# A change to a kernel

A Trainium2 kernel in raw Bass. Each change is traced through the code before it is run; then its result is given, and at the end why.

## The inputs

From the reference program:

~~~python
kernel_name = 'mk_decoder_preln_d1_seqx_r8_6ef2df'
~~~

The reference program's inputs, by name, type and shape:

~~~text
x: float32 [8, 256, 128]
ctx_1024: float32 [8, 1601, 128]
mask_Bx1x1xS2_ff0: float32 [8, 1, 1, 1601]
L0_attn_Wq: float32 [128, 128]
L0_attn_Wk: float32 [128, 128]
L0_attn_Wv: float32 [128, 128]
L0_attn_Wo: float32 [128, 128]
L0_attn_rel_emb: float32 [32, 16]
L0_xattn_cq_w: float32 [128, 128]
L0_xattn_cq_b: float32 [128]
L0_xattn_ck_w: float32 [128, 128]
L0_xattn_ck_b: float32 [128]
L0_xattn_cv_w: float32 [128, 128]
L0_xattn_cv_b: float32 [128]
L0_xattn_co_w: float32 [128, 128]
L0_xattn_co_b: float32 [128]
L0_xattn_co_g: float32 [128]
L0_xattn_co_be: float32 [128]
L0_xattn_sq_w: float32 [128, 128]
L0_xattn_sq_b: float32 [128]
L0_xattn_sk_w: float32 [128, 128]
L0_xattn_sk_b: float32 [128]
L0_xattn_sv_w: float32 [128, 128]
L0_xattn_sv_b: float32 [128]
L0_xattn_so_w: float32 [128, 128]
L0_xattn_so_b: float32 [128]
L0_xattn_so_g: float32 [128]
L0_xattn_so_be: float32 [128]
L0_xattn_fi_w: float32 [128, 512]
L0_xattn_fi_b: float32 [512]
L0_xattn_fo_w: float32 [512, 128]
L0_xattn_fo_b: float32 [128]
L0_xattn_fo_g: float32 [128]
L0_xattn_fo_be: float32 [128]
L0_ffn_w_gate: float32 [128, 8]
L0_ffn_w_gate_up: float32 [8, 128, 1024]
L0_ffn_w_down: float32 [8, 512, 128]
~~~

## The kernel

This version passes the check below. Parts that the changes do not touch are left out, as marked.

~~~python
import numpy as np
import concourse.bass as bass
from concourse import mybir
from contextlib import ExitStack
F32 = mybir.dt.float32
BF16 = mybir.dt.bfloat16
U32 = mybir.dt.uint32
ALU = mybir.AluOpType
ACT = mybir.ActivationFunctionType
AX = mybir.AxisListType
B, S, D = 8, 256, 128
H, HD = 16, 8
NCTX = 1601
TOK = B * S
NT = TOK // 128
QT = S // 128
# ... lines 17 to 24 stand in the diff
E = 8
EPS = 1e-5
NBUCKET = 32
NREL = 2 * S - 1
BW = S + 128
CTX_TILES = (NCTX + 127) // 128
LAST_BATCH = B - 1
# ... lines 32 to 36 left out
def head_selector():
    sel = np.zeros((128, 2 * (HD + 1)), np.float32)
    for c in range(4):
        for r in range(HD + 1):
            sel[32 * c + r, (HD + 1) * (c % 2) + r] = 1.0
    return sel
class Build:
    def __init__(self, nc, ins, out):
        self.nc, self.ins, self.out = nc, ins, out
        self.stack = ExitStack()
        self.names = 0
        self.sems = []
    def sb(self, name, shape, dt=F32, stack=None):
        self.names += 1
        return (stack or self.stack).enter_context(self.nc.sbuf_tensor(f"{name}_{self.names}", shape, dt))
    def sem(self, name, stack):
        self.names += 1
        if not self.sems:
            stack.callback(self.clear)
        self.sems.append(self.nc.alloc_semaphore(f"{name}_{self.names}"))
        return self.sems[-1]
# ... lines 58 to 61 left out
def allocate(k):
# ... lines 63 to 66 left out
    k.XT = k.sb("XT", [128, TOK])
    k.WQK = k.sb("WQK", [128, 6, D])
    k.WVO = k.sb("WVO", [128, 6, D])
    k.FI = k.sb("FI", [128, FF])
    k.FO = k.sb("FO", [128, FT, D])
    k.ROWS = k.sb("ROWS", [128, 11, D])
    k.COLS = k.sb("COLS", [128, 12])
    k.ID = k.sb("ID", [128, 128])
    k.IDB = k.sb("IDB", [128, 128], BF16)
    k.FLIP = k.sb("FLIP", [128, 128], BF16)
    k.SEL = k.sb("SEL", [128, 2 * (HD + 1)])
# ... lines 78 to 82 left out
    k.RING = [bank[:, :] for bank in k.BANK]
    k.PO, k.PX = k.BANK[6], k.BANK[7]
    def dram(name, shape, dt):
        return nc.dram_tensor(name, shape, dt, kind="Internal")
    k.dU = dram("bias_keys", [3, H, NREL], BF16)
# ... lines 88 to 94 stand in the diff
COL = {"cq": 0, "ck": 1, "sq": 2, "sk": 3, "fi": 4}
# ... lines 96 to 101 stand in the diff
        raw = k.sb("raw", [128, 4, D], stack=st)
# ... lines 103 to 140 stand in the diff
            for dst, src in loads:
                sp.dma_start(dst, src).then_inc(loaded, 16)
# ... lines 143 to 170 stand in the diff
            nc.vector.tensor_copy(prow[0:1, 4:8, :], brow[0:1, 4:8, :]).then_inc(dve, 1)
            v.wait_ge(table, 1)
            nc.vector.tensor_copy(f[:, :], k.RING[0][0:H, 0:NREL]).then_inc(dve, 1)
            v.wait_ge(dve, 7)
            nc.vector.tensor_copy(fu[:, 0, :], f[:, :]).then_inc(dve, 1)
            v.wait_ge(dve, 8)
            nc.vector.tensor_tensor(f[:, :], f[:, :], fu[:, 0, :], ALU.subtract).then_inc(dve, 1)
# ... lines 178 to 182 left out
            nc.vector.tensor_copy(fv[:, :], k.RING[1][0:H, 0:NREL]).then_inc(dve, 1)
            v.wait_ge(w_t, 1)
            for i in range(4):
                src = k.RING[2][:, 128 * i:128 * (i + 1)]
# ... lines 187 to 192 left out
            for c in (COL["cq"], COL["sq"]):
                nc.vector.tensor_scalar(k.COLS[:, 8 + c:9 + c], k.RING[3][:, c:c + 1], SCALE, None, ALU.mult)
        @block.tensor
        def _(pe):
            pe.wait_ge(loaded, n_loads)
            for i in range(2):
# ... lines 199 to 209 stand in the diff
    nc = k.nc
    with ExitStack() as st:
        stats = k.sem("stats", st)
        meanvar = k.sem("meanvar", st)
# ... lines 214 to 218 left out
        block = st.enter_context(nc.Block())
        @block.vector
        def _(v):
            for t in range(NT):
                nc.vector.bn_stats(k.STAT[:, t, :], src[:, t, :]).then_inc(stats, 1)
            for t in range(NT):
                v.wait_ge(stats, t + 1)
                nc.vector.bn_aggr(k.MV[:, t, :], k.STAT[:, t, :]).then_inc(meanvar, 1)
            v.wait_ge(meanvar, NT)
            nc.vector.tensor_scalar(k.RSTD[:, :], k.MV[:, :, 1], EPS, None, ALU.add).then_inc(eps_added, 1)
            v.wait_ge(rstd, 1)
            for t in range(NT):
                nc.vector.tensor_scalar(dst[:, t, :], src[:, t, :], k.MV[:, t, 0:1], k.RSTD[:, t:t + 1],
                                        ALU.subtract, ALU.mult).then_inc(normed, 1)
        @block.gpsimd
        def _(pl):
            pl.wait_ge(eps_added, 1)
            nc.gpsimd.tensor_tensor(k.RSTD[:, :], k.RSTD[:, :], k.HALF[:, :], ALU.pow).then_inc(rstd, 1)
        @block.tensor
        def _(pe):
            for g in range(NT // 4):
                pe.wait_ge(normed, 4 * (g + 1))
                for j in range(4):
                    last = nc.tensor.transpose(k.RING[g][:, 128 * j:128 * (j + 1)], dst[:, 4 * g + j, :], k.ID[:, :])
                last.then_inc(turned, 1)
        @block.scalar
        def _(act):
            for g in range(NT // 4):
                act.wait_ge(turned, g + 1)
                nc.scalar.activation(k.XT[:, 512 * g:512 * (g + 1)], k.RING[g], ACT.Copy)
def split_parts(eng, ns, sem, base, parts, x):
    ns.tensor_copy(parts[0], x).then_inc(sem, 1)
    eng.wait_ge(sem, base + 1)
    ns.tensor_tensor(x, x, parts[0], ALU.subtract).then_inc(sem, 1)
    eng.wait_ge(sem, base + 2)
    ns.tensor_copy(parts[1], x).then_inc(sem, 1)
    eng.wait_ge(sem, base + 3)
    ns.tensor_tensor(parts[2], x, parts[1], ALU.subtract).then_inc(sem, 1)
# ... lines 257 to 281 stand in the diff
                    t = 4 * g + j
                    last = nc.tensor.matmul(k.RING[g][:, 128 * j:128 * (j + 1)], k.XT[:, 128 * t:128 * (t + 1)],
                                            k.WVO[:, wq, :], start=True, stop=True)
                last.then_inc(v_ready, 1)
        @block.scalar
# ... lines 287 to 304 stand in the diff
                if bv is None:
                    nc.vector.tensor_copy(k.VN[:, 4 * g:4 * g + 4, :], src)
# ... lines 307 to 344 stand in the diff
        flipped = [t[:, :, :].bitcast(BF16).rearrange("p t d -> p (t d)")[:, 0:H // 2 * BW] for t in (k.Y, k.CA)]
        loaded, turned, taken = k.sem("loaded", st), k.sem("turned", st), k.sem("taken", st)
        out = k.UQ[:, :, :].rearrange("p h c -> p (h c)")
        pieces = [(half, a) for half in range(2) for a in range(0, H // 2 * BW, 512)]
        block = st.enter_context(nc.Block())
        @block.sync
        def _(sp):
            for half in range(2):
                src = bass.AP(tensor=k.dV.ap().tensor, offset=half * H // 2 * NREL,
                              ap=[[1, 128], [NREL, H // 2], [1, BW]])
                sp.dma_start(flipped[half].rearrange("p (h c) -> p h c", h=H // 2), src).then_inc(loaded, 16)
            for a in range(3):
                src = bass.AP(tensor=k.dU.ap().tensor, offset=a * H * NREL, ap=[[1, 128], [NREL, H], [1, BW]])
                sp.dma_start(k.U[:, a, :, :], src).then_inc(loaded, 16)
            sp.wait_ge(loaded, 80)
        @block.tensor
        def _(pe):
            pe.wait_ge(loaded, 80)
            for i, (half, a) in enumerate(pieces):
                if i >= 2:
                    pe.wait_ge(taken, i - 1)
                nc.tensor.matmul(k.RING[i % 2], k.FLIP[:, :], flipped[half][:, a:a + 512], start=True, stop=True).then_inc(turned, 1)
        @block.scalar
        def _(act):
            for i, (half, a) in enumerate(pieces):
                act.wait_ge(turned, i + 1)
                o = half * (H // 2 * BW) + a
                nc.scalar.copy(out[:, o:o + 512], k.RING[i % 2]).then_inc(taken, 1)
# ... lines 373 to 376 left out
def cross_plan(p):
    T, G, LEAD = CTX_TILES, 4 * QT * 2, 3
# ... lines 379 to 394 left out
def phase_attention(k, name):
    nc = k.nc
    cross, bias = name == "C", name == "A"
    T = CTX_TILES if cross else QT
    N = NCTX if cross else S
    rows = [min(128, N - 128 * t) for t in range(T)]
    CW = (NCTX + 3) // 4
    chunks = [(c * CW, min(CW, N - c * CW)) for c in range(4)]
    grains = ([(s, qt, a, w) for s in range(2) for qt in range(QT) for a, w in chunks]
              if cross else [(s, None, 0, N) for s in range(2)])
    G = len(grains)
    NV = (T + 1) // 2
    NP = 8 if cross else 4
    GRAIN_BANKS, SCORE_BANKS, PM = (k.BANK[0:3], k.BANK[3:6], k.PX) if cross else (k.BANK[0:2], k.BANK[3:6], k.BANK[2])
# ... lines 409 to 415 stand in the diff
        PT = k.sb("PT", [128, NP, 2 * S], stack=st) if cross else k.XT[:, :].rearrange("p (r n) -> p r n", r=NP)
        OT = k.sb("OT", [128, 2, S], stack=st)
        MG = k.sb("MG", [128, 4, 4, 4], stack=st)
        MN = k.sb("MN", [128, 4, 4], stack=st)
        MP = k.sb("MP", [128, 4, 4, 3], BF16, stack=st)
# ... lines 421 to 424 left out
        if cross:
            CN = k.sb("CN", [128, T, D], stack=st)
            CT = k.sb("CT", [128, T * 128], stack=st)
            KF = k.sb("KF", [128, 2, CW], stack=st)
            KPARTS = k.sb("KPARTS", [128, 3, N], BF16, stack=st)
        def sem(n):
            return k.sem(n, st)
        m_ready, m_read = sem("m_ready"), sem("m_read")
# ... lines 433 to 438 stand in the diff
            ctx_in, ctx_turned, ctx_t_taken = sem("ctx_in"), sem("ctx_turned"), sem("ctx_t_taken")
            k_made, k_taken, k_split, k_stored = sem("k_made"), sem("k_taken"), sem("k_split"), sem("k_stored")
            v_made, v_taken = sem("v_made"), sem("v_taken")
            kp_in = [sem(f"kp_in{p}") for p in range(PAIRS)]
        block = st.enter_context(nc.Block())
        def units(b, p, per, extra=0):
            return b * (PAIRS * per) + (p * per + extra)
        def shift(b, p, by):
            return (b, p + by) if p + by < PAIRS else (b + 1, p + by - PAIRS)
        def plan(b, p, last):
            items = []
# ... lines 450 to 468 left out
        def _(pe):
# ... lines 470 to 476 left out
            def keys(p, b, a, n):
                if cross:
                    return k.KP[:, p, a:a + n]
                return k.KP[:, p, bass.ds(b * S + a, n)]
            def grain(b, p, g):
                s, qt, a, w = grains[g]
# ... lines 483 to 488 stand in the diff
                    last = nc.tensor.matmul(bank[:, 0:w], k.QP[:, p, s, bass.ds(b * S + 128 * qt, 128)],
                                            keys(p, b, a, w), start=True, stop=True)
                else:
                    for qt in range(QT):
                        last = nc.tensor.matmul(bank[:, S * qt:S * (qt + 1)],
                                                k.QP[:, p, s, bass.ds(b * S + 128 * qt, 128)],
                                                keys(p, b, 0, S), start=True, stop=True)
                last.then_inc(m_ready, 1)
            def score_tile(b, p, t):
                if t == 0:
                    pe.wait_ge(m_rows, units(b, p, 1, 1))
                slot, ago = ring_slot(p * T + t, 3, PAIRS * T)
                bank = SCORE_BANKS[slot]
                pe.wait_ge(exp_done, units(b, p, T, t - ago + 1 + EXP0))
# ... lines 503 to 510 left out
                last.then_inc(s_ready, 1)
            def values(b, p, i):
                tiles = [t for t in (2 * i, 2 * i + 1) if t < T]
                pe.wait_ge(exp_done, units(b, p, T, tiles[-1] + 1 + EXP0))
                if i == 0:
                    pe.wait_ge(o_read, units(b, p, 1, ONE))
                    pe.wait_ge(vp_ready, units(b, p, 1, 1))
# ... lines 518 to 524 left out
            def max_rows(b, p):
                pe.wait_ge(max_split, units(b, p, 4, 4 + SPLIT0))
# ... lines 527 to 531 left out
            def head_sums(b, p):
                pe.wait_ge(o_read, units(b, p, 1, 1 + ONE))
# ... lines 534 to 538 left out
            def prepare(b, what, i):
                done = b * 4 + (i + 1)
                if what == "T":
                    if i == 0:
                        pe.wait_ge(ctx_in, b * 32 + 32)
# ... lines 544 to 547 left out
                    last.then_inc(ctx_turned, 1)
# ... lines 549 to 553 left out
                    nc.tensor.matmul(k.PX[:, 0:w], k.WQK[:, WQ["C"] + 1, :], CT[:, a:a + w],
                                     start=True, stop=True).then_inc(k_made, 1)
# ... lines 556 to 580 left out
        def _(act):
# ... lines 582 to 623 left out
        def _(v):
# ... lines 625 to 658 left out
            def divide(b, p):
# ... lines 660 to 663 left out
                v.wait_ge(rec_done, units(b, p, 1, 1))
# ... lines 665 to 668 left out
            def take_values(b, i, first=False):
                v.wait_ge(v_made, b * 4 + (i + 1))
                if not first:
                    v.wait_ge(vp_ready, b * PAIRS)
# ... lines 673 to 676 left out
                last.then_inc(v_taken, 1)
# ... lines 678 to 692 left out
        def _(pl):
            pl.sem_inc(max_split, SPLIT0)
            if cross:
                pl.sem_inc(k_split, SPLIT0 - 4)
# ... lines 697 to 703 left out
            def split_maxima(b, p):
                pl.wait_ge(neg_ready, units(b, p, 1, 1))
                pl.wait_ge(m_turned, units(b, p, 1, MT0 - 3))
                x, parts = MN[:, p % 4, :], [MP[:, p % 4, :, a] for a in range(3)]
                copy(parts[0], x).then_inc(max_split, 1)
                pl.wait_ge(max_split, units(b, p, 4, 1 + SPLIT0))
                nc.gpsimd.tensor_tensor(x, x, parts[0], ALU.subtract).then_inc(max_split, 1)
                pl.wait_ge(max_split, units(b, p, 4, 2 + SPLIT0))
                copy(parts[1], x).then_inc(max_split, 1)
                pl.wait_ge(max_split, units(b, p, 4, 3 + SPLIT0))
                nc.gpsimd.tensor_tensor(parts[2], x, parts[1], ALU.subtract).then_inc(max_split, 1)
            def split_keys(b, i):
                pl.wait_ge(k_taken, b * 4 + (i + 1))
                a, w = chunks[i]
                x, parts, done = KF[:, i % 2, 0:w], [KPARTS[:, j, a:a + w] for j in range(3)], SPLIT0 - 4 + 4 * i
                copy(parts[0], x).then_inc(k_split, 1)
                pl.wait_ge(k_split, b * 16 + (done + 1))
                nc.gpsimd.tensor_tensor(x, x, parts[0], ALU.subtract).then_inc(k_split, 1)
                pl.wait_ge(k_split, b * 16 + (done + 2))
                copy(parts[1], x).then_inc(k_split, 1)
                pl.wait_ge(k_split, b * 16 + (done + 3))
                nc.gpsimd.tensor_tensor(parts[2], x, parts[1], ALU.subtract).then_inc(k_split, 1)
            def place_values(b, p):
# ... lines 727 to 729 left out
                else:
                    src = k.VN[:, bass.ds(b * QT, QT), 16 * p:16 * (p + 1)].rearrange("p t (s c) -> p t s c", s=2)
                    nc.gpsimd.tensor_copy(VP[:, p, :, :, 0:HD], src).then_inc(vp_ready, 1)
            def step(b, p, last):
                if p == PAIRS - 2 and not last:
                    if cross:
                        pl.wait_ge(v_taken, b * 4 + 8)
                    pl.wait_ge(pv_done, units(b, PAIRS - 2, NV, NV + PV0))
                    for slot in range(PAIRS - 1):
                        place_values(b + 1, slot)
                if p == PAIRS - 1 and not last:
                    pl.wait_ge(pv_done, units(b, PAIRS - 1, NV, NV + PV0))
                    place_values(b + 1, PAIRS - 1)
# ... lines 743 to 749 stand in the diff
            pl.wait_ge(vp_cleared, 2)
            for what, i in first_rounds:
                if what == "K":
                    split_keys(0, i)
            if cross:
                pl.wait_ge(v_taken, 4)
# ... lines 756 to 799 stand in the diff
        CT = k.sb("CT", [128, 2, 512], stack=st)
        GE = k.sb("GE", [128, 2, FT, 512], stack=st) if ffn else None
        HS = k.sb("HS", [128, NT, D], stack=st)
        SQ = k.sb("SQ", [128, NT], stack=st)
# ... lines 804 to 808 left out
        block = st.enter_context(nc.Block())
        @block.tensor
        def _(pe):
# ... lines 812 to 826 left out
            def project(g):
                if g >= 2:
                    pe.wait_ge(added, g - 1)
                pe.wait_ge(ca_taken, (g + 1) * (FT if ffn else 1))
# ... lines 831 to 852 left out
        def _(act):
            for g in range(NG):
                if ffn:
                    if g >= 2:
                        act.wait_ge(projected, g - 1)
                    for f in range(FT):
                        i = FT * g + f
                        act.wait_ge(ca_turned, i + 1)
                        nc.scalar.activation(GE[:, g % 2, f, :], k.RING[i % 4], ACT.Gelu,
                                             bias=k.COLS[:, COL["fi"] + f:COL["fi"] + f + 1]).then_inc(ca_taken, 1)
                else:
                    act.wait_ge(ca_turned, g + 1)
                    if g >= 2:
                        act.wait_ge(projected, g - 1)
                    nc.scalar.copy(CT[:, g % 2, :], k.RING[g % 2]).then_inc(ca_taken, 1)
            if gain is not None:
                for g in range(NG):
                    act.wait_ge(turned, g + 1)
                    nc.scalar.copy(k.XT[:, 512 * g:512 * (g + 1)], k.RING[g])
        @block.vector
        def _(v):
# ... lines 874 to 887 left out
            if gain is not None:
# ... lines 889 to 894 left out
                for g in range(NG):
                    four = slice(4 * g, 4 * g + 4)
                    for t in range(4 * g, 4 * g + 4):
                        nc.vector.tensor_scalar(HS[:, t, :], HS[:, t, :], k.MV[:, t, 0:1], k.RSTD[:, t:t + 1],
                                                ALU.subtract, ALU.mult).then_inc(normed, 1)
# ... lines 900 to 911 left out
        def _(pl):
            if gain is not None:
                pl.wait_ge(eps_added, 1)
                nc.gpsimd.tensor_tensor(k.RSTD[:, :], k.RSTD[:, :], k.HALF[:, :], ALU.pow).then_inc(rstd, 1)
def phase_experts(k):
    nc = k.nc
    CH = 4
    with ExitStack() as st:
        WG = k.sb("WG", [128, E], stack=st)
# ... lines 921 to 932 left out
        AC = k.sb("AC", [128, 2, FT, 512], stack=st)
        small_in, w_in = k.sem("small_in", st), [k.sem("w_in0", st), k.sem("w_in1", st)]
        logits, step, exp_done = k.sem("logits", st), k.sem("gate_step", st), k.sem("exp_done", st)
        g_made, u_made, silu_done, act_done = (k.sem(n, st) for n in ("g_made", "u_made", "silu_done", "act_done"))
# ... lines 937 to 948 stand in the diff
                sp.dma_start(WD[:, slot, :, :],
                             dn[bass.ds(e * FF, FF), :].rearrange("(f p) n -> p f n", p=128)).then_inc(w_in[slot], 16)
            load(0, 0)
            load(1, 1)
            with sp.Fori(0, E // 2 - 1) as i:
                for slot in range(2):
                    sp.wait_ge(down, i * (2 * CH) + CH * (slot + 1))
                    load(i * 2 + (slot + 2), slot)
            sp.wait_ge(added, E * CH + Z)
            sp.dma_start(k.out.rearrange("b (q p) d -> p (b q) d", p=128), k.X[:, :, :]).then_inc(out_done, 16)
            sp.wait_ge(out_done, 16)
        @block.tensor
        def _(pe):
            pe.wait_ge(small_in, 32)
# ... lines 963 to 966 left out
            def up(e, slot, c):
                for f in range(FT):
# ... lines 969 to 973 left out
                    nc.tensor.matmul(k.RING[2 + f % 2], WU[:, slot, FF + 128 * f:FF + 128 * (f + 1)],
                                     k.XT[:, 512 * c:512 * (c + 1)], start=True, stop=True).then_inc(u_made, 1)
            def down_products(e, slot, c):
                pe.wait_ge(act_done, e * PER + (c * FT + FT + Z))
# ... lines 978 to 995 left out
        def _(act):
            act.sem_inc(silu_done, Z)
            act.wait_ge(step, 2)
            nc.scalar.activation(LG[:, :, :], LG[:, :, :], ACT.Exp).then_inc(exp_done, 1)
            with act.Fori(0, E) as e:
                for c in range(CH):
                    for f in range(FT):
                        i = e * PER + (c * FT + f)
                        act.wait_ge(g_made, i + 1)
                        act.wait_ge(act_done, i - 3 + Z)
                        nc.scalar.activation(SI[:, f, :], k.RING[f % 2], ACT.Silu).then_inc(silu_done, 1)
        @block.vector
        def _(v):
# ... lines 1009 to 1011 left out
            def then(ins):
                n[0] += 1
                ins.then_inc(step, 1)
# ... lines 1015 to 1031 left out
            v.wait_ge(small_in, 32)
# ... lines 1033 to 1058 left out
                for c in range(CH):
                    if c + 1 < CH:
                        multiply(e, c + 1)
                    accumulate(e, c)
def program(nc, ins, out):
# ... lines 1064 to 1074 stand in the diff
                k.U = k.sb("U", [128, 3, H, BW], BF16, stack=bias)
                k.UQ = k.sb("UQ", [128, H, BW], BF16, stack=bias)
                phase_load_bias(k)
                phase_attention(k, "A")
            phase_output(k, 1, None, k.X, None, None)
            phase_norm(k, k.X, k.Y)
            phase_projections(k, "C", 8 + COL["cq"], None, None, keys=False)
            phase_attention(k, "C")
            phase_output(k, 3, ROW["co_b"], k.Y, ROW["co_g"], ROW["co_be"])
            phase_projections(k, "S", 8 + COL["sq"], COL["sk"], ROW["sv_b"], keys=True)
            phase_attention(k, "S")
            phase_output(k, 5, ROW["so_b"], k.Y, ROW["so_g"], ROW["so_be"])
# ... lines 1087 to 1110 stand in the diff
        ins[name] = nc.dram_tensor(f"in_{name}", a.shape, _mybir.dt.from_np(a.dtype), kind="ExternalInput").ap()
    out = nc.dram_tensor("out", (B, S, D), F32, kind="ExternalOutput").ap()
    program(nc, ins, out)
    r = _run(nc, [arrays], core_ids=[0])
    return r.results[0]["out"]
~~~

## The check

Each version is built for the chip and then run in the instruction-level simulator with its race detector on. The run must end, and the outputs must be finite and agree with the reference within bounds. A version can fail by a data race, a semaphore race, a deadlock, NaN or inf, wrong values, a read of memory that it has not written, or a refusal by the build. The simulator fills memory that was never written with NaN and refuses most reads of bytes that still belong to an earlier tile.

## Change 1, to the kernel above

~~~diff
--- before.py
+++ after.py
@@ -17,8 +17,10 @@
 PAIRS = H // 2
 TERMS_Q = (0, 0, 0, 1, 1, 2)
 TERMS_K = (0, 1, 2, 0, 1, 0)
-HROWS = 8 * len(TERMS_Q)
-ROW_M, ROW_MASK = 2 * HROWS, 2 * HROWS + 3
+TROWS = 2 * HD
+ROW_M, ROW_MASK = TROWS * len(TERMS_Q), TROWS * len(TERMS_Q) + 3
+K_RUNS = ((0, 3), (3 * TROWS, 2), (5 * TROWS, 1))
+ONES = float(np.array([0x3F803F80], np.uint32).view(np.float32)[0])
 SCALE = float(HD) ** -0.5
 FF = 512
 FT = FF // 128
@@ -88,7 +90,7 @@
     k.dV = dram("bias_queries", [H, NREL], BF16)
     k.dQ = [dram(f"q_parts{i}", [3, 2, HD, PAIRS, TOK], BF16) for i in range(3)]
     k.dK = [dram(f"k_parts{i}", [3, 2, HD, PAIRS, TOK], BF16) for i in range(3)]
-    k.dC = dram("ctx_k_parts", [B, 2, 3, HD, PAIRS, NCTX], BF16)
+    k.dC = dram("ctx_k_parts", [B, 3, 2, HD, PAIRS, NCTX], BF16)
     k.dMask = dram("mask_parts", [B, 3, NCTX], BF16)
 ROW = {n: i for i, n in enumerate(["cv_b", "co_b", "co_g", "co_be", "sv_b", "so_b", "so_g", "so_be",
                                    "fo_b", "fo_g", "fo_be"])}
@@ -96,6 +98,8 @@
 WQ = {"A": 0, "C": 2, "S": 4}
 def permuted(ap):
     return ap.rearrange("a (p s d) -> a s d p", p=PAIRS, s=2)
+def zeros(k, shape):
+    return bass.AP(tensor=k.ins["zeros"].tensor, offset=0, ap=[[0, n] for n in shape] + [[1, TOK // 2]])
 def phase_setup(k):
     nc, I = k.nc, k.ins
     with ExitStack() as st:
@@ -103,38 +107,30 @@
         qk = k.sb("qk", [128, 4, D], stack=st)
         brow = k.sb("brow", [1, 8, D], stack=st)
         prow = k.sb("prow", [1, 8, D], stack=st)
-        flip = k.sb("flip", [128, 128], stack=st)
+        const = k.sb("const", [128, 256 + k.SEL.shape[1]], stack=st)
         emb = k.sb("emb", [NBUCKET, H], stack=st)
         hot = k.sb("hot", [NBUCKET, 2, NREL], stack=st)
         f = k.sb("f", [H, NREL], stack=st)
         fu = k.sb("fu", [H, 3, NREL], BF16, stack=st)
         fv = k.sb("fv", [H, NREL], BF16, stack=st)
-        mask = k.sb("mask", [B, NCTX], stack=st)
-        mparts = k.sb("mparts", [B, 3, NCTX], BF16, stack=st)
         loaded = k.sem("loaded", st)
         w_t = k.sem("weights_transposed", st)
         bias_t = k.sem("bias_columns", st)
         table = k.sem("bias_table", st)
         table_read = k.sem("table_read", st)
         dve = k.sem("dve_step", st)
-        pool = k.sem("pool_step", st)
+        filled = k.sem("filled", st)
         stored = k.sem("stored", st)
-        n_loads = 0
         block = st.enter_context(nc.Block())
         loads = [(k.X[:, :, :], I["x"].rearrange("b (q p) d -> p (b q) d", p=128)),
-                 (k.ID[:, :], I["ident"]), (flip[:, :], I["flip"]), (k.SEL[:, :], I["sel"]), (emb[:, :], I["L0_attn_rel_emb"]),
-                 (hot[:, 0, :], I["hot_falling"]), (hot[:, 1, :], I["hot_rising"]),
-                 (mask[:, :], I["mask_Bx1x1xS2_ff0"].rearrange("b x y n -> (b x y) n")),
-                 (k.FI[:, :], I["L0_xattn_fi_w"]),
-                 (k.FO[:, :, :], I["L0_xattn_fo_w"].rearrange("(f p) n -> p f n", p=128))]
-        loads += [(raw[:, i, :], I[f"L0_attn_W{n}"]) for i, n in enumerate("qkvo")]
-        loads += [(qk[:, i, :], I[f"L0_xattn_{n}_w"]) for i, n in enumerate(["cq", "ck", "sq", "sk"])]
-        loads += [(k.WVO[:, i, :], I[f"L0_xattn_{n}_w"]) for i, n in ((2, "cv"), (3, "co"), (4, "sv"), (5, "so"))]
-        loads += [(brow[0:1, i, :], I[f"L0_xattn_{n}_b"].rearrange("(a n) -> a n", a=1))
-                  for i, n in enumerate(["cq", "ck", "sq", "sk"])]
-        loads += [(brow[0:1, 4:8, :], I["L0_xattn_fi_b"].rearrange("(a f n) -> a f n", a=1, f=FT))]
-        loads += [(k.ROWS[:, i, :], I[f"L0_xattn_{n}"].rearrange("(a n) -> a n", a=1).broadcast_to([128, D]))
-                  for n, i in ROW.items()]
+                 (const[:, :], I["constants"]), (raw[:, :, :], I["attention_w"].rearrange("w p n -> p w n")),
+                 (qk[:, :, :], I["qk_w"].rearrange("w p n -> p w n")),
+                 (brow[0:1, :, :], I["column_b"].unsqueeze(0)), (emb[:, :], I["rel_emb"]),
+                 (hot[:, :, :], I["hot"]),
+                 (k.WVO[:, 2:6, :], I["vo_w"].rearrange("w p n -> p w n")),
+                 (k.FI[:, :], I["fi_w"]),
+                 (k.FO[:, :, :], I["fo_w"].rearrange("(f p) n -> p f n", p=128)),
+                 (k.ROWS[:, :, :], I["row_vectors"].unsqueeze(0).broadcast_to([128, len(ROW), D]))]
         n_loads = 16 * len(loads)
         @block.sync
         def _(sp):
@@ -143,28 +139,28 @@
             sp.wait_ge(dve, 11)
             sp.dma_start(k.dU.ap().rearrange("a h n -> h a n"), fu[:, :, :]).then_inc(stored, 16)
             sp.dma_start(k.dV.ap(), fv[:, :]).then_inc(stored, 16)
-            sp.wait_ge(pool, 4)
-            sp.dma_start(k.dMask.ap(), mparts[:, :, :]).then_inc(stored, 16)
+            sp.wait_ge(filled, 3)
+            sp.dma_start(k.QP[ROW_M:ROW_M + 3, :, :, :].rearrange("r p s n -> r (p s) n").bitcast(F32),
+                         zeros(k, [3, 2 * PAIRS])).then_inc(stored, 16)
             sp.wait_ge(stored, 48)
         @block.gpsimd
         def _(pl):
-            pl.wait_ge(loaded, n_loads)
-            nc.gpsimd.tensor_copy(mparts[:, 0, :], mask[:, :]).then_inc(pool, 1)
-            pl.wait_ge(pool, 1)
-            nc.gpsimd.tensor_tensor(mask[:, :], mask[:, :], mparts[:, 0, :], ALU.subtract).then_inc(pool, 1)
-            pl.wait_ge(pool, 2)
-            nc.gpsimd.tensor_copy(mparts[:, 1, :], mask[:, :]).then_inc(pool, 1)
-            pl.wait_ge(pool, 3)
-            nc.gpsimd.tensor_tensor(mparts[:, 2, :], mask[:, :], mparts[:, 1, :], ALU.subtract).then_inc(pool, 1)
+            nc.gpsimd.memset(k.QP[96:128, :, :, :].bitcast(F32), ONES).then_inc(filled, 1)
+            nc.gpsimd.memset(k.KP[96:128, :, :].bitcast(F32), 0.0).then_inc(filled, 1)
+            pl.wait_ge(filled, 2)
+            nc.gpsimd.memset(k.KP[96:99, :, :].bitcast(F32), ONES).then_inc(filled, 1)
         @block.vector
         def _(v):
             nc.vector.memset(k.HALF[:, :], -0.5)
+            nc.vector.memset(k.QP[0:96, :, :, :].bitcast(F32), 0.0)
             v.wait_ge(loaded, n_loads)
+            nc.vector.tensor_copy(k.ID[:, :], const[:, 0:128])
+            nc.vector.tensor_copy(k.SEL[:, :], const[:, 256:])
             for i in range(4):
                 nc.vector.tensor_copy(k.WQK[:, 2 + i, :].rearrange("a (s d p) -> a s d p", s=2, d=HD),
                                       permuted(qk[:, i, :])).then_inc(dve, 1)
-            nc.vector.tensor_copy(k.FLIP[:, :], flip[:, :])
-            nc.vector.tensor_copy(k.IDB[:, :], k.ID[:, :]).then_inc(dve, 1)
+            nc.vector.tensor_copy(k.FLIP[:, :], const[:, 128:256])
+            nc.vector.tensor_copy(k.IDB[:, :], const[:, 0:128]).then_inc(dve, 1)
             for i in range(4):
                 last = nc.vector.tensor_copy(prow[0:1, i, :].rearrange("a (s d p) -> a s d p", s=2, d=HD),
                                              permuted(brow[0:1, i, :]))
@@ -199,11 +195,11 @@
                 nc.tensor.matmul(k.RING[i][0:H, 0:NREL], emb[:, :], hot[:, i, :],
                                  start=True, stop=True).then_inc(table, 1)
             for i in range(4):
-                last = nc.tensor.transpose(k.RING[2][:, 128 * i:128 * (i + 1)], raw[:, i, :], k.ID[:, :])
+                last = nc.tensor.transpose(k.RING[2][:, 128 * i:128 * (i + 1)], raw[:, i, :], const[:, 0:128])
             last.then_inc(w_t, 1)
             pe.wait_ge(dve, 6)
             for i in range(8):
-                last = nc.tensor.matmul(k.RING[3][:, i:i + 1], prow[0:1, i, :], k.ID[0:1, 0:1],
+                last = nc.tensor.matmul(k.RING[3][:, i:i + 1], prow[0:1, i, :], const[0:1, 0:1],
                                         start=True, stop=True)
             last.then_inc(bias_t, 1)
 def phase_norm(k, src, dst, then_transpose=True):
@@ -257,25 +253,26 @@
 def phase_projections(k, name, bq, bk, bv, keys):
     nc = k.nc
     wq, n = WQ[name], {"A": 0, "C": 1, "S": 2}[name]
-    items = [("q", c) for c in range(4)] + ([("k", c) for c in range(4)] if keys else [])
+    items = [(what, c) for c in range(4) for what in ("qk" if keys else "q")]
     with ExitStack() as st:
-        xf = k.sb("xf", [128, 2, 512], stack=st)
+        xf = k.sb("xf", [128, 4, 512], stack=st)
         parts = k.sb("parts", [128, 2, 3, TOK], BF16, stack=st)
+        mask = k.sb("mask", [B, NCTX], stack=st) if name == "C" else None
+        mparts = k.sb("mparts", [B, 3, NCTX], BF16, stack=st) if name == "C" else None
         projected = k.sem("projected", st)
         copied = k.sem("copied", st)
-        split = k.sem("split", st)
+        split = [k.sem("split_even", st), k.sem("split_odd", st)]
         v_ready = k.sem("v_ready", st)
-        cleared = k.sem("cleared", st)
         stored = k.sem("stored", st)
-        loaded = k.sem("loaded", st)
-        v_taken = k.sem("v_taken", st)
+        mask_in = k.sem("mask_in", st)
+        mask_split = k.sem("mask_split", st)
         block = st.enter_context(nc.Block())
         @block.tensor
         def _(pe):
             for i, (what, c) in enumerate(items):
-                if i >= 2:
-                    pe.wait_ge(copied, i - 1)
-                nc.tensor.matmul(k.RING[4 + i % 2], k.WQK[:, wq + (what == "k"), :], k.XT[:, 512 * c:512 * (c + 1)],
+                if i >= 4:
+                    pe.wait_ge(copied, i - 3)
+                nc.tensor.matmul(k.RING[4 + i % 4], k.WQK[:, wq + (what == "k"), :], k.XT[:, 512 * c:512 * (c + 1)],
                                  start=True, stop=True).then_inc(projected, 1)
             for g in range(NT // 4 if keys else 0):
                 for j in range(4):
@@ -287,18 +284,21 @@
         def _(act):
             for i, (what, c) in enumerate(items):
                 act.wait_ge(projected, i + 1)
-                if i >= 2:
-                    act.wait_ge(split, 4 * (i - 1))
+                if i >= 4:
+                    act.wait_ge(split[i % 2], 4 * (i // 2 - 1))
                 bias = (bq if what == "q" else bk)
-                nc.scalar.activation(xf[:, i % 2, :], k.RING[4 + i % 2], ACT.Identity,
+                nc.scalar.activation(xf[:, i % 4, :], k.RING[4 + i % 4], ACT.Identity,
                                      bias=k.COLS[:, bias:bias + 1] if bias is not None else 0.0,
                                      scale=SCALE if what == "q" else 1.0).then_inc(copied, 1)
+        def split_items(eng, ns, odd):
+            for i, (what, c) in enumerate(items):
+                if i % 2 == odd:
+                    eng.wait_ge(copied, i + 1)
+                    split_parts(eng, ns, split[odd], 4 * (i // 2),
+                                [parts[:, int(what == "k"), a, 512 * c:512 * (c + 1)] for a in range(3)], xf[:, i % 4, :])
         @block.vector
         def _(v):
-            for i, (what, c) in enumerate(items):
-                v.wait_ge(copied, i + 1)
-                split_parts(v, nc.vector, split, 4 * i,
-                            [parts[:, int(what == "k"), a, 512 * c:512 * (c + 1)] for a in range(3)], xf[:, i % 2, :])
+            split_items(v, nc.vector, 0)
             for g in range(NT // 4 if keys else 0):
                 v.wait_ge(v_ready, g + 1)
                 src = k.RING[g].rearrange("p (t d) -> p t d", t=4)
@@ -307,38 +307,35 @@
                 else:
                     nc.vector.tensor_tensor(k.VN[:, 4 * g:4 * g + 4, :], src,
                                             k.ROWS[:, bv:bv + 1, :].broadcast_to([128, 4, D]), ALU.add)
+            if name == "C":
+                v.wait_ge(mask_in, 16)
+                split_parts(v, nc.vector, mask_split, 0, [mparts[:, a, :] for a in range(3)], mask[:, :])
         @block.gpsimd
         def _(pl):
-            if name == "A":
-                nc.gpsimd.memset(k.QP[0:96, :, :, :], 0.0).then_inc(cleared, 1)
-                nc.gpsimd.memset(k.QP[96:128, :, :, :], 1.0).then_inc(cleared, 1)
-                pl.wait_ge(cleared, 2)
-            nc.gpsimd.memset(k.QP[96:99, :, :, :], 0.0).then_inc(cleared, 1)
-            if name != "C":
-                nc.gpsimd.memset(k.KP[96:128, :, :], 0.0).then_inc(cleared, 1)
-                pl.wait_ge(cleared, 4 if name == "A" else 2)
-                nc.gpsimd.memset(k.KP[96:99, :, :], 1.0)
+            split_items(pl, nc.gpsimd, 1)
         @block.sync
         def _(sp):
+            if name == "C":
+                sp.dma_start(mask[:, :], k.ins["mask"].rearrange("b x y n -> (b x y) n")).then_inc(mask_in, 16)
             made = 0
-            sides = [("q", k.dQ[n], k.QP)] + ([("k", k.dK[n], k.KP)] if keys else [])
-            for j, (what, dram, _) in enumerate(sides):
-                sp.wait_ge(split, 16 * (j + 1))
-                for a in range(3):
-                    sp.dma_start(dram.ap()[a].rearrange("s d p n -> (s d p) n"), parts[:, j, a, :]).then_inc(stored, 16)
-                sp.wait_ge(stored, 48 * (j + 1))
-                if what == "q" and name == "A":
-                    sp.wait_ge(cleared, 2)
-                for s in range(2):
-                    for t in range(len(TERMS_Q)):
-                        r = HROWS * s + HD * t
-                        if what == "q":
-                            dst, part = k.QP[r:r + HD, :, s, :], TERMS_Q[t]
-                        else:
-                            dst, part = k.KP[r:r + HD, :, :], TERMS_K[t]
-                        sp.dma_start(dst, dram.ap()[part, s]).then_inc(loaded, 16)
-                        made += 1
-            sp.wait_ge(loaded, 16 * made)
+            if name != "A":
+                sp.dma_start(k.QP[ROW_M:ROW_M + 3, :, :, :].rearrange("r p s n -> r (p s) n").bitcast(F32),
+                         zeros(k, [3, 2 * PAIRS])).then_inc(stored, 16)
+                made += 1
+            if name == "S":
+                sp.dma_start(k.KP[ROW_MASK:ROW_MASK + 3, :, :].bitcast(F32), zeros(k, [3, PAIRS])).then_inc(stored, 16)
+                made += 1
+            for i, (what, c) in enumerate(items):
+                sp.wait_ge(split[i % 2], 4 * (i // 2 + 1))
+                dram = (k.dQ if what == "q" else k.dK)[n].ap().rearrange("a s d p n -> (s d p) a n")
+                sp.dma_start(dram[:, :, 512 * c:512 * (c + 1)],
+                             parts[:, int(what == "k"), :, 512 * c:512 * (c + 1)]).then_inc(stored, 16)
+                made += 1
+            if name == "C":
+                sp.wait_ge(mask_split, 4)
+                sp.dma_start(k.dMask.ap(), mparts[:, :, :]).then_inc(stored, 16)
+                made += 1
+            sp.wait_ge(stored, 16 * made)
 def phase_load_bias(k):
     nc = k.nc
     with ExitStack() as st:
@@ -409,7 +406,8 @@
     NG = len(GRAIN_BANKS)
     EARLY = 3 if cross else 5
     fours = [list(range(t, min(t + 4, T))) for t in range(0, T, 4)]
-    LOADS = 7
+    LOADS = len(K_RUNS) + 1
+    QK_LOADS = 2 * len(TERMS_Q) + (0 if cross else len(K_RUNS))
     EXP0, PV0, READ0, ONE, SPLIT0, MT0 = 8, 8, 8, 1, 16, 4
     with ExitStack() as st:
         VP = k.sb("VP", [128, PAIRS, T, 2, HD + 1], stack=st)
@@ -433,6 +431,7 @@
         neg_ready, max_split, m_turned, m_rows = sem("neg_ready"), sem("max_split"), sem("m_turned"), sem("m_rows")
         s_ready, exp_done, pv_done = sem("s_ready"), sem("exp_done"), sem("pv_done")
         o_read, sums_turned, rec_done, sums_done = sem("o_read"), sem("sums_turned"), sem("rec_done"), sem("sums_done")
+        qk_in = sem("qk_in")
         vp_ready, psum_cleared, vp_cleared = sem("vp_ready"), sem("psum_cleared"), sem("vp_cleared")
         vn_cleared = sem("vn_cleared")
         if cross:
@@ -483,6 +482,8 @@
                 slot, ago = ring_slot(p * G + g, NG, PAIRS * G)
                 bank = GRAIN_BANKS[slot]
                 pe.wait_ge(m_read, units(b, p, G, g - ago + 1 + READ0))
+                if p == 0 and g == 0:
+                    pe.wait_ge(qk_in, b * (16 * QK_LOADS) + 16 * QK_LOADS)
                 if cross:
                     if g == 0:
                         pe.wait_ge(kp_in[p], b * (16 * LOADS) + 16 * LOADS)
@@ -743,7 +744,7 @@
                 for what, i, ub, up in plan(b, p, last):
                     if what == "K":
                         if i == 0:
-                            pl.wait_ge(k_stored, b * 96 + 96)
+                            pl.wait_ge(k_stored, b * 48 + 48)
                         split_keys(ub, i)
                     elif what == "neg":
                         split_maxima(ub, up)
@@ -756,44 +757,58 @@
             for slot in range(PAIRS):
                 place_values(0, slot)
             all_steps(pl, step)
-        if cross:
-            @block.sync
-            def _(sp):
-                ctx = k.ins["ctx_1024"].rearrange("b n d -> (b n) d")
-                dC = k.dC.ap().rearrange("b s a d p n -> (b s a d) p n")
-                dM = k.dMask.ap().rearrange("b a n -> (b a) n")
-                full = NCTX // 128
-                def load_context(b):
-                    sp.dma_start(CN[:, 0:full, :], ctx[bass.ds(b * NCTX, full * 128), :]
-                                 .rearrange("(t p) d -> p t d", p=128)).then_inc(ctx_in, 16)
-                    sp.dma_start(CN[0:rows[full], full, :],
-                                 ctx[bass.ds(b * NCTX + full * 128, rows[full]), :]).then_inc(ctx_in, 16)
-                def store_parts(b):
-                    sp.wait_ge(k_split, b * 16 + (16 + SPLIT0 - 4))
+        @block.sync
+        def _(sp):
+            which = {"A": 0, "C": 1, "S": 2}[name]
+            dQ, dK = (d[which].ap().rearrange("a s d p n -> (a s d) p n") for d in (k.dQ, k.dK))
+            def load_batch(b):
+                tokens = bass.ds(b * S, S)
+                if not cross:
+                    for r, parts in K_RUNS:
+                        sp.dma_start(k.KP[r:r + TROWS * parts, :, tokens],
+                                     dK[0:TROWS * parts, :, tokens]).then_inc(qk_in, 16)
+                for t, part in enumerate(TERMS_Q):
                     for s in range(2):
-                        for a in range(3):
-                            r = (s * 3 + a) * HD
-                            sp.dma_start(dC[bass.ds(b * 48 + r, HD), :, :].rearrange("d p n -> (d p) n"),
-                                         KPARTS[64 * s:64 * (s + 1), a, :]).then_inc(k_stored, 16)
-                    sp.wait_ge(k_stored, b * 96 + 96)
-                def load_keys(b, p):
-                    for s in range(2):
-                        for t, parts in ((0, 3), (3, 2), (5, 1)):
-                            r = HROWS * s + HD * t
-                            sp.dma_start(k.KP[r:r + HD * parts, p, 0:N],
-                                         dC[bass.ds(b * 48 + 24 * s, HD * parts), p, :]).then_inc(kp_in[p], 16)
-                    sp.dma_start(k.KP[ROW_MASK:ROW_MASK + 3, p, 0:N], dM[bass.ds(b * 3, 3), :]).then_inc(kp_in[p], 16)
-                load_context(0)
-                store_parts(0)
+                        r, src = TROWS * t + HD * s, TROWS * part + HD * s
+                        sp.dma_start(k.QP[r:r + HD, :, s, tokens], dQ[src:src + HD, :, tokens]).then_inc(qk_in, 16)
+            if not cross:
+                with sp.Fori(0, B) as b:
+                    load_batch(b)
+                return
+            ctx = k.ins["ctx"].rearrange("b n d -> (b n) d")
+            dC = k.dC.ap().rearrange("b a s d p n -> (b a s d) p n")
+            dM = k.dMask.ap().rearrange("b a n -> (b a) n")
+            full = NCTX // 128
+            per_batch = 3 * TROWS
+            def load_context(b):
+                sp.dma_start(CN[:, 0:full, :], ctx[bass.ds(b * NCTX, full * 128), :]
+                             .rearrange("(t p) d -> p t d", p=128)).then_inc(ctx_in, 16)
+                sp.dma_start(CN[0:rows[full], full, :],
+                             ctx[bass.ds(b * NCTX + full * 128, rows[full]), :]).then_inc(ctx_in, 16)
+            def store_parts(b):
+                sp.wait_ge(k_split, b * 16 + (16 + SPLIT0 - 4))
+                for a in range(3):
+                    sp.dma_start(dC[bass.ds(b * per_batch + TROWS * a, TROWS), :, :].rearrange("r p n -> (r p) n"),
+                                 KPARTS[:, a, :]).then_inc(k_stored, 16)
+                sp.wait_ge(k_stored, b * 48 + 48)
+            def load_keys(b, p):
+                for r, parts in K_RUNS:
+                    sp.dma_start(k.KP[r:r + TROWS * parts, p, 0:N],
+                                 dC[bass.ds(b * per_batch, TROWS * parts), p, :]).then_inc(kp_in[p], 16)
+                sp.dma_start(k.KP[ROW_MASK:ROW_MASK + 3, p, 0:N], dM[bass.ds(b * 3, 3), :]).then_inc(kp_in[p], 16)
+            load_context(0)
+            load_batch(0)
+            store_parts(0)
+            for p in range(PAIRS):
+                load_keys(0, p)
+            with sp.Fori(0, LAST_BATCH) as b:
+                sp.wait_ge(ctx_turned, b * 4 + 4)
+                load_context(b + 1)
+                load_batch(b + 1)
+                store_parts(b + 1)
                 for p in range(PAIRS):
-                    load_keys(0, p)
-                with sp.Fori(0, LAST_BATCH) as b:
-                    sp.wait_ge(ctx_turned, b * 4 + 4)
-                    load_context(b + 1)
-                    store_parts(b + 1)
-                    for p in range(PAIRS):
-                        sp.wait_ge(s_ready, units(b, p, T, T))
-                        load_keys(b + 1, p)
+                    sp.wait_ge(s_ready, units(b, p, T, T))
+                    load_keys(b + 1, p)
 def phase_output(k, o_weight, o_bias, residual, gain, beta, ffn=False):
     nc = k.nc
     with ExitStack() as st:
@@ -937,12 +952,12 @@
         down, added, out_done = (k.sem(n, st) for n in ("down", "added", "out_done"))
         Z = 4
         block = st.enter_context(nc.Block())
-        gu = k.ins["L0_ffn_w_gate_up"].rearrange("e d f -> (e d) f")
-        dn = k.ins["L0_ffn_w_down"].rearrange("e f n -> (e f) n")
+        gu = k.ins["w_gate_up"].rearrange("e d f -> (e d) f")
+        dn = k.ins["w_down"].rearrange("e f n -> (e f) n")
         PER = CH * FT
         @block.sync
         def _(sp):
-            sp.dma_start(WG[:, :], k.ins["L0_ffn_w_gate"]).then_inc(small_in, 16)
+            sp.dma_start(WG[:, :], k.ins["w_gate"]).then_inc(small_in, 16)
             sp.dma_start(IOTA[:, :], k.ins["iota"]).then_inc(small_in, 16)
             def load(e, slot):
                 sp.dma_start(WU[:, slot, :], gu[bass.ds(e * D, D), :]).then_inc(w_in[slot], 16)
@@ -1064,11 +1079,11 @@
     k = Build(nc, ins, out)
     with k.stack:
         allocate(k)
-        phase_setup(k)
         with ExitStack() as st:
             k.VN = k.sb("VN", [128, NT, D], stack=st)
             k.KP = k.sb("KP", [128, PAIRS, TOK], BF16, stack=st)
             k.QP = k.sb("QP", [128, PAIRS, 2, TOK], BF16, stack=st)
+            phase_setup(k)
             phase_norm(k, k.X, k.Y)
             phase_projections(k, "A", None, None, None, keys=True)
             with ExitStack() as bias:
@@ -1087,24 +1102,31 @@
         phase_output(k, None, ROW["fo_b"], k.Y, ROW["fo_g"], ROW["fo_be"], ffn=True)
         phase_norm(k, k.X, k.Y)
         phase_experts(k)
-_INS = ["x", "ctx_1024", "mask_Bx1x1xS2_ff0"] + [f"L0_attn_{n}" for n in ("Wq", "Wk", "Wv", "Wo", "rel_emb")] + [
-    f"L0_xattn_{n}" for n in ("cq_w", "cq_b", "ck_w", "ck_b", "cv_w", "cv_b", "co_w", "co_b", "co_g", "co_be",
-                              "sq_w", "sq_b", "sk_w", "sk_b", "sv_w", "sv_b", "so_w", "so_b", "so_g", "so_be",
-                              "fi_w", "fi_b", "fo_w", "fo_b", "fo_g", "fo_be")] + [
-    "L0_ffn_w_gate", "L0_ffn_w_gate_up", "L0_ffn_w_down"]
 def constants():
     hot = one_hot_positions()
-    return {"ident": np.eye(128, dtype=np.float32), "flip": np.ascontiguousarray(np.eye(128, dtype=np.float32)[::-1]), "sel": head_selector(),
-            "hot_falling": np.ascontiguousarray(hot[:, ::-1]), "hot_rising": hot,
+    eye = np.eye(128, dtype=np.float32)
+    return {"constants": np.concatenate([eye, eye[::-1], head_selector()], axis=1),
+            "hot": np.stack([hot[:, ::-1], hot], axis=1), "zeros": np.zeros(TOK // 2, np.float32),
             "iota": np.ascontiguousarray(np.broadcast_to(np.arange(E, dtype=np.float32), (128, E)))}
+def layout(v):
+    def stack(names):
+        return np.stack([v[f"L0_{n}"] for n in names])
+    return {"x": v["x"], "ctx": v["ctx_1024"], "mask": v["mask_Bx1x1xS2_ff0"], "rel_emb": v["L0_attn_rel_emb"],
+            "attention_w": stack(["attn_Wq", "attn_Wk", "attn_Wv", "attn_Wo"]),
+            "qk_w": stack([f"xattn_{n}_w" for n in ("cq", "ck", "sq", "sk")]),
+            "vo_w": stack([f"xattn_{n}_w" for n in ("cv", "co", "sv", "so")]),
+            "column_b": np.concatenate([stack([f"xattn_{n}_b" for n in ("cq", "ck", "sq", "sk")]),
+                                        v["L0_xattn_fi_b"].reshape(FT, D)]),
+            "row_vectors": stack([f"xattn_{n}" for n in ROW]),
+            "fi_w": v["L0_xattn_fi_w"], "fo_w": v["L0_xattn_fo_w"], "w_gate": v["L0_ffn_w_gate"],
+            "w_gate_up": v["L0_ffn_w_gate_up"], "w_down": v["L0_ffn_w_down"]}
 def kernel(**inputs):
     import numpy as _np
     import concourse.bacc as _bacc
     from concourse import mybir as _mybir
     from concourse.bass_utils import run_bass_kernel_spmd as _run
     nc = _bacc.Bacc("TRN2", target_bir_lowering=False, num_devices=1)
-    data = {n: _np.ascontiguousarray(inputs[n]) for n in _INS}
-    data.update(constants())
+    data = {n: _np.ascontiguousarray(a) for n, a in {**layout(inputs), **constants()}.items()}
     arrays, ins = {}, {}
     for name, a in data.items():
         arrays[f"in_{name}"] = a
~~~

### Trace

1. The hunks in order.
   - Constants: `TROWS = 16`, `ROW_M = 96`, `ROW_MASK = 99`, `K_RUNS`, `ONES`; `dC` becomes `[B, 3, 2, ...]`.
   - `zeros()` is a step-0 DRAM source.
   - `phase_setup`: `const` replaces separate loads, packed inputs, gpsimd memsets of QP and KP counted by `filled`, a zero DMA counted by `stored`.
   - `phase_projections`: items alternate q/k, four `xf` slots and banks 4 to 7, `split` becomes two semaphores (vector and gpsimd), mask split moves here, the QP/KP reloads and `loaded` go.
   - `phase_attention`: `LOADS = 4`, `QK_LOADS`, new `qk_in`, a PE wait on it, `k_stored` at 48 per batch, a sync block for all three attentions with `load_batch`.
   - Experts: input names. `program`: setup runs after VN/KP/QP are allocated. Host side: `layout` and packed constants.

2. Row layout. `ROW_M = 16 * 6 = 96`, equal to the old `2 * 48`; ROW_MASK is 99. Term t, head s sits in rows 16t+8s to 16t+8s+7. `K_RUNS` puts parts 0,1,2 at row 0, parts 0,1 at row 48, part 0 at row 80, ending at row 96; this is TERMS_K. QP for a given s receives only that s's eight rows of each term, while KP has both heads. The other eight must be zero: `nc.vector.memset(k.QP[0:96, :, :, :].bitcast(F32), 0.0)` supplies that, and later loads never write the wrong-s rows. The products are right.

3. Are rows 96 to 127 right? QP[96:128] gets the pair of bf16 ones (0x3F80 twice). KP[96:128] gets zero, then after `filled >= 2` KP[96:99] gets ones. `sp.wait_ge(filled, 3)` precedes the zero DMA into QP[96:99]. Shapes: `r (p s) n` bitcast is [3, 16, 1024]; `zeros(k, [3, 16])` is [3, 16, TOK//2 = 1024]. For KP it is [3, 8, 1024]. A DMA source may repeat, as the Trainium skill states in its DMA rules. Start partitions 0 and 96 are quadrant starts, and gpsimd touches only SBUF. C and S zero QP[96:99] again, S zeroes the mask rows. This closes.

4. Setup inputs. `const` is 256 + 18 = 274 wide; the host concatenates 128 + 128 + 18. `column_b` is 4 + 4 rows = 8, matching brow. `row_vectors` has 11 rows in ROW order. PE now uses `const` after `loaded`, so the uncounted copies to k.ID and k.SEL are not read by PE within setup. Their later readers lie past the block end. The dve increments stay 4 + 1 before prow, so `pe.wait_ge(dve, 6)` and `dve, 11` keep their sense. `stored` gets three DMAs, 48, waited in full.

5. Projections slots. For i = 4, PE waits `copied >= 1` (item 0's bank read). ACT waits `split[0] >= 4*(2-1) = 4`, item 0 done. For i = 7, PE waits `copied >= 4`; ACT waits `split[1] >= 4*(3-1) = 8`, item 3 done. The value matmuls use banks 0 to 3, disjoint from 4 to 7. With C there are four q items, so no reuse. Vector items are even, gpsimd items odd, each with a base of `4 * (i // 2)`: one engine per semaphore, one count per step. The store waits `4 * (i // 2 + 1)`, e.g. item 7 at 16. Is `stored` waited partially? No: only `sp.wait_ge(stored, 16 * made)` at the end, with made counting every DMA. The zero DMAs touch QP/KP, nothing else in that block does. The mask splits take four counts and `mask_split, 4` precedes the dMask store. This closes.

6. DRAM layouts. `(s d p) a n` gives [128, 3, 512] on both sides. In attention, `a s d p n -> (a s d) p n` gives 48 rows; `dQ[src:src+8, :, tokens]` is [8, 8, 256], and so is `QP[r:r+8, :, s, tokens]`. For dC, rows `b*48 + 16a` of 16 by 8 pairs are 128 rows, matching `KPARTS[:, a, :]`. `k_stored` gets 3 DMAs per batch = 48, waited in full by sync before the next batch stores, and gpsimd waits `b*48+48`. Each `kp_in[p]` gets 4 DMAs; the next load for p waits for `s_ready` of batch b, which follows PE's wait on `kp_in[p]`. No overlap of generations there.

7. Space. VN 8 KiB, KP 32 KiB and QP 64 KiB now coexist with setup's scratch of about 24 KiB; attention A has U (36 KiB) and UQ (12 KiB) beside those same tensors and its own scratch. Projections C adds xf 8, parts 24, mask 6.3 and mparts 9.4 KiB, no more than the cross attention's scratch. No reason for a refusal.

8. Data hazards of `load_batch`. It writes tokens b*256 to b*256+255 of QP rows 0 to 95, and KP rows 0 to 95 in A and S. PE reading batch b touches other tokens than the writes for b+1. The first read of a batch is `grain(b, 0, 0)`, with `pe.wait_ge(qk_in, b * (16 * QK_LOADS) + 16 * QK_LOADS)`. The count per batch is 12 + 3 = 15 DMAs in A and S, 12 in C; totals match, so no hang.

9. Does that wait actually name its own batch's DMAs? In A: `with sp.Fori(0, B) as b: load_batch(b)`. The loop contains no wait. Sync issues batch 0's 15 DMAs (240 increments), then batch 1's 15, and so on up to 8 * 240 = 1920, all onto the one `qk_in`. PE waits 240 for batch 0. Increments from batch 1's DMAs may arrive while some DMA of batch 0 is still in flight. For instance, 14 DMAs of batch 0 give 224, and one of batch 1 gives 16 more: 240 is met with one part of QP or KP still unlanded.

10. Can queue order close it? The Trainium skill's DMA page states that completion is not FIFO per issuing engine, and warns that two in-flight DMAs sharing one semaphore let the later one's early increments fill the count, asking for one semaphore per in-flight slot. These DMAs use 8-row and 48- or 32-row destinations, hence differing engine counts (8 against 16). So issue order does not help. A middle trip, b = 4, waits for 1200 with batches 5 to 7 possibly in flight; the same. Only b = 7 waits for 1920, the whole total, and is sound.

11. Is C the same? There `load_batch(b + 1)` follows `ctx_turned >= b*4+4`. `ctx_turned` comes from context transposes, guarded by `ctx_in`. The printed `store_parts(b)` waits `k_split` and `k_stored`; neither implies `qk_in` of batch b. Before batch 1's loads, sync waits only for context and key work of batch 0, and not on `qk_in`. The weaker case, but A, which comes earlier, already has no wait at all.

12. Weighing. Layout, zero fill, slots and sums close. The one open fault is `qk_in`: partial waits on a semaphore whose later batches are already issued, first met in attention A at PE's wait for 240. It is certain by structure that different increments can meet that wait. The stale data that may follow is only possible on some schedules. The forecast is a semaphore race on `qk_in`. What could spare it is a detector that treats one queue's DMAs as completing in order.

Verdict before the run: it fails with a semaphore race (chance of passing: 24 in 100).

### Result

The version failed with a semaphore race.

~~~text
SemaphoreRace: PE (I-566) waits for semaphore $113 qk_in_84 >= 240, which can be met by SP (I-2567) (incremented it to 16), SP (I-2574) (incremented it to 32), SP (I-2581) (incremented it to 48), SP (I-2584) (incremented it to 64), SP (I-2595) (incremented it to 80), SP (I-2602) (incremented it to 96), SP (I-2609) (incremented it to 112), SP (I-2616) (incremented it to 128), SP (I-2623) (incremented it to 144), SP (I-2634) (incremented it to 160), SP (I-2645) (incremented it to 176), SP (I-2652) (incremented it to 192), SP (I-2659) (incremented it to 208), SP (I-2666) (incremented it to 224), SP (I-2677) (incremented it to 240) and also by SP (I-2584) (incremented it to 64), SP (I-2595) (incremented it to 80), SP (I-2602) (incremented it to 96), SP (I-2609) (incremented it to 112), SP (I-2616) (incremented it to 128), SP (I-2623) (incremented it to 144), SP (I-2634) (incremented it to 16
~~~

## Trying a fix

Step 9 found it: PE's `qk_in >= 240` is batch 0's 15 DMAs in attention A, and the cut message's second list omits I-2567, I-2574 and I-2581. Sync must await each batch before issuing another; a wait closing `load_batch` also covers C and S.

~~~diff
--- before.py
+++ after.py
@@ -772,4 +772,5 @@
                         r, src = TROWS * t + HD * s, TROWS * part + HD * s
                         sp.dma_start(k.QP[r:r + HD, :, s, tokens], dQ[src:src + HD, :, tokens]).then_inc(qk_in, 16)
+                sp.wait_ge(qk_in, b * (16 * QK_LOADS) + 16 * QK_LOADS)
             if not cross:
                 with sp.Fori(0, B) as b:
~~~

Batch b + 1's increments now come after every increment that the wait for batch b counts, so PE's wait is exact. The counts match: 15 DMAs give 240 in A and S, 12 give 192 in C. The new wait depends only on DMAs already issued, so it adds no deadlock. The remaining risk is a fault hidden behind the first, in C or S or in a left-out reader of QP or KP. Chance of passing: 80 in 100.

The patched version passed the check.

The run confirms that the closing wait clears the race and that no second fault shows; the patched version was not run on a chip. The patch cures the fault. It gives up overlap between batches' loads, and in C it also holds `store_parts(b + 1)` behind the query loads. "must" is too strong: separate semaphores would also do.

## Why change 1 failed

The rule, in line with the Trainium skill's DMA page and the message: where a wait counts the increments of DMAs, an increment that it does not count must be ordered after the wait or after the increments that the wait counts, and completion is not FIFO per issuing engine. Before the change, `phase_projections` loaded QP and KP whole and closed with `sp.wait_ge(loaded, 16 * made)`, a full total. On a chip there is reason to expect stale reads: that page reports them from shared semaphores, and an eight-row load lets the sequencer write 8 of its 16 at once.

The trace in hindsight. The forecast was right. Steps 9 and 10 decided it and hold, though step 10 leaves out the 16-row key load, which by the same rule also uses 16 engines. The result settles the doubt in step 12: the detector does not treat one queue's DMAs as completing in order. Step 11's fault in C is not named by the message, and it rested on printed waits, with the guards of `ctx_turned` partly left out. In the patched version `load_batch` closes with its own wait, so C is covered whatever those guards are.

To carry over. When loads move into a per-batch loop that counts on one semaphore, check what orders the next batch's increments after the consumer's wait or after the increments that it counts. The issuing queue can wait for each batch's full total or for the consumer's progress, or the batches in flight can use separate semaphores; a consumer's cumulative wait alone does not separate them.
